# Multi-head attention with layer norms and residual, then gated feed-forward

A Trainium2 kernel in raw Bass, and a series of changes to it. Each change is traced through the code, then its result is given.

`attention_pass` runs one turn per batch element, and every engine walks the same 32 steps of a turn in its own queue. In a step PE forms scores, score blocks for the row maxima, contexts and pieces of the q, k, v and o projections; the projections formed inside a turn pass through the single PSUM bank `side`, counted by `side_full` and `side_free`. SP copies the two fp16 parts of q and k from `qkT` into the stacks `q_st` and `k_st`, and moves contexts and denominators between `ctx_odd`, `ctx_raw` and `den`. ScalarE takes exponentials and reciprocals, VectorE reduces maxima and drains banks, and GpSimd multiplies contexts by inverted denominators, adds residuals and rounds feed-forward weights. Only explicit semaphore counts order the engines, and the last turn already loads feed-forward tiles into space that the attention tiles give up.

## The inputs

The reference program's inputs, by name, type and shape:

~~~text
L0_attn_hidden_states: float32 [8, 512, 512]
L0_attn_Wq: float32 [512, 512]
L0_attn_bq: float32 [512]
L0_attn_Wk: float32 [512, 512]
L0_attn_bk: float32 [512]
L0_attn_Wv: float32 [512, 512]
L0_attn_bv: float32 [512]
L0_attn_Wo: float32 [512, 512]
L0_attn_bo: float32 [512]
L0_ffn_gate_w: float32 [512, 1536]
L0_ffn_up_w: float32 [512, 1536]
L0_ffn_down_w: float32 [1536, 512]
L0_ffn_gate_scale: float32 [1536]
L0_ffn_up_scale: float32 [1536]
L0_ffn_down_scale: float32 [512]
~~~

## The kernel

This version passes the check below. Parts that the changes do not touch are left out, as marked.

~~~python
from contextlib import ExitStack
import concourse.bass as bass
from concourse import mybir
F32 = mybir.dt.float32
F32R = mybir.dt.float32r
F16 = mybir.dt.float16
BF16 = mybir.dt.bfloat16
I32 = mybir.dt.int32
ALU = mybir.AluOpType
ACT = mybir.ActivationFunctionType
AX = mybir.AxisListType
P = 128
NH = 32
D = 16
GH = 4
EPS = 1e-5
SETS = 4
LEAD = 28
RING = 3
UNIT = 4096.0
IDENT, SUMS, STACKS_CLEAR, ONES, CONSTS = 2, 5, 7, 8, 8
PRODUCTS = ((0, 0), (0, 1), (1, 0))
FILL = (1 + 2 * len(PRODUCTS)) * 16
PARTS = 2
MAXROWS = PARTS * 16
AGGR = 7
def aggregate(dve, *args):
    sums(dve, *args)
    spreads(dve, *args)
def sums(dve, n, T, width, stats, mean, spread, varpe, stat_done, step_done, half=0.5):
    dve.wait_ge(stat_done, n * T + T)
    dve.tensor_tensor(spread[:, 0, :], stats[:, :, 1], stats[:, :, 4], ALU.add).then_inc(step_done, 1)
    dve.tensor_tensor(spread[:, 1, :], stats[:, :, 1], stats[:, :, 4], ALU.subtract).then_inc(step_done, 1)
    dve.tensor_tensor(spread[:, 2, :], stats[:, :, 2], stats[:, :, 5], ALU.add).then_inc(step_done, 1)
def spreads(dve, n, T, width, stats, mean, spread, varpe, stat_done, step_done, half=0.5):
# ... lines 36 to 42 left out
def layer(nc, x, Wq, bq, Wk, bk, Wv, bv, Wo, bo, gate_w, up_w, down_w, gate_s, up_s, down_s, out):
    with ExitStack() as ctx:
        B, S, H = x.shape
        middle = nc.dram_tensor("middle_rows", [B + 1, S, H], F32, kind="Internal").ap()
        ident = ctx.enter_context(nc.sbuf_tensor("ident", [P, P], F32))
# ... lines 48 to 53 left out
def ffn_tiles(nc, ctx, B, S, H, I):
    T = S // P
    KC = H // P
    F = I // P
    sb = lambda name, shape, dt=F32: ctx.enter_context(nc.sbuf_tensor(name, shape, dt))
    ps = lambda name, shape: ctx.enter_context(nc.psum_tensor(name, shape, F32))
    sem = lambda name: ctx.enter_context(nc.semaphore(name))
# ... lines 61 to 95 left out
def attention_pass(nc, ctx, block, ident, x, Wq, bq, Wk, bk, Wv, bv, Wo, bo, ffn_weights, ffn_scales, middle):
    B, S, H = x.shape
    T = S // P
    KC = H // P
    G = NH // GH
    O = G // 2
    STEPS = G * T
    turns = ExitStack()
    sb = lambda name, shape, dt=F32: turns.enter_context(nc.sbuf_tensor(name, shape, dt))
    keep = lambda name, shape, dt=F32: ctx.enter_context(nc.sbuf_tensor(name, shape, dt, side="right"))
    ps = lambda name, shape: turns.enter_context(nc.psum_tensor(name, shape, F32))
    sem = lambda name: ctx.enter_context(nc.semaphore(name))
    w_h = {n: (keep if n == "o" else sb)(f"w{n}_high", [P, KC, H], F32R) for n in "qkvo"}
    w_l = {n: (keep if n == "o" else sb)(f"w{n}_low", [P, KC, H], F32R) for n in "qkvo"}
    b_qk = keep("bias_qk", [P, 2, O])
    bv_rows = sb("bias_v_rows", [P, H])
    bo_rows = keep("bias_o_rows", [P, H])
    minus_half = keep("minus_half", [P, T])
    x_rows = sb("x_rows", [P, T, H])
    x_res = keep("x_residual", [P, 2, H])
    y = keep("y", [P, T, H])
    xT_h = sb("xT_high", [P, KC, S], F32R)
    xT_l = sb("xT_low", [P, KC, S], F32R)
    qkT = sb("qkT", [P, 4, S], F16)
    b_row, b_turned = y[0:1, 0:2, :], y[0:1, 2:4, :]
    shift = sb("channel_shift", [P, H])
    shift_bits = sb("channel_shift_bits", [P, H], I32)
    factor = sb("channel_factors", [P, 2, H], I32)
    zeros = sb("zeros", [32, 2, S], F16)
    ones = sb("ones", [P, P], F32R)
    v_one = sb("v_around_ones", [P, 2, T, NH // 2, 3, D])
    q_st = sb("q_stack", [P, SETS * 2, S], F16)
    k_st = sb("k_stack", [P, SETS * 2, S], F16)
    probs = sb("probs", [P, 2, GH, S])
    cT_h = keep("ctxT_high", [P, O, S], F32R)
# ... lines 131 to 166 left out
    ln_offset = {n: sem(f"ln_{n}_offset") for n in ("in", "out")}
    xn_ready = sem("xn_ready")
    side_full = sem("side_full")
    side_free = sem("side_free")
    xTh = sem("xT_high_ready")
    v_half = sem("v_half_copied")
    rot_full = sem("rot_full")
    rot_free = sem("rot_free")
    qk_h = sem("qk_high_ready")
    stack_in = [sem(f"stack_in{i}") for i in range(SETS)]
    max_step = sem("max_high_ready")
    m_in = [sem(f"max_rows_in{i}") for i in range(2)]
    st_full = sem("scores_full")
    p_full = sem("probs_ready")
    pv_done = sem("contexts_added")
    c0_out = sem("even_contexts_read")
    c1_out = sem("odd_contexts_read")
    den_even = sem("denominators_even_in")
    den_odd = sem("denominators_odd_in")
    ctx_in = sem("contexts_odd_in")
    den_ln = sem("denominators_ln")
    den_rec = sem("denominators_inverted")
# ... lines 189 to 198 left out
    MAXIMA = NH * T
    XT0 = 13
    def maximum(i):
        g, k = divmod(i, GH * T)
        return "s", g, k // (2 * T) * 2 + 1 - k % 2, k // 2 % T
    def rot_start(lo, hi):
        for i in range(lo, hi):
            yield maximum(i), 0
            if i == GH * T + 3:
                yield ("t", 0), 0
# ... lines 209 to 222 left out
    def probs_free(s):
        return PROBS0 + s - RING + 1
# ... lines 225 to 233 left out
    NEXT = 17
# ... lines 235 to 240 left out
    SIDES = len(side_order)
    START_BANKS = (side, cps, work[2])
    b_square = xT_l[0:1, 0:2, :]
    q_size = ctx_raw[:, 0, :]
    def side_step(b, n):
        what, i, lo, hi = side_steps.get(n, (None, 0, 0, 0))
        later = b + of_next(n)
        if b == 0 and n == 0:
            lo = 0
        return (what, i, lo, hi, later) if ((what, i), later) in side_at else (None, 0, 0, 0, 0)
    def side_end(b, n):
        item = side_ends.get(n)
        return (item, b + of_next(n)) if item and (item, b + of_next(n)) in side_at else None
    def of_next(n):
        return 1 if n >= NEXT else 0
    def filled(n, g):
        return (n * (G // SETS) + g // SETS + 1) * FILL
    def slots(g):
        s = g % SETS
        return slice(s * 2, s * 2 + 2)
    MAGIC_AT, SUM_AT, BIG_AT, ROUND_AT, STORE_AT = (
        (6, 10, 14, 20, 26), (7, 11, 15, 23, 29), (8, 12, 16, 24, 30), (9, 13, 18, 25, 31), (10, 14, 19, 26, 31))
    gate_w, up_w, down_w = ffn_weights
    I = gate_w.shape[1]
    gate_d = nc.dram_tensor("gate_rounded", [H, I], F16, kind="Internal").ap()
    up_d = nc.dram_tensor("up_rounded", [H, I], F16, kind="Internal").ap()
    down_d = nc.dram_tensor("down_rounded", [I, H], F16, kind="Internal").ap()
# ... lines 268 to 281 left out
    def job_at(steps, b, n):
        j = b * len(steps) + steps.index(n) if n in steps else len(jobs)
        return j if j < len(jobs) else None
    turns.close()
    ffn = ffn_tiles(nc, ctx, B, S, H, I)
    XS = 1024.0
    DOWN_PARTS = 4
# ... lines 289 to 294 left out
    def _(sp):
        def load_weight(n, W, slot):
            dst = probs[:, slot]
            if n == "o":
                v = W.rearrange("(o e j d) n -> j e d o n", o=O, e=2, j=GH)
                for j in range(GH):
                    for e in range(2):
                        lo = 32 * j + D * e
                        sp.dma_start(dst[lo:lo + D, :, :], v[j, e]).then_inc(w_in[n], 16)
            else:
                sp.dma_start(dst, W.rearrange("(c p) n -> p c n", p=P)).then_inc(w_in[n], 16)
        def load_x(n):
            sp.dma_start(x_rows[:], x[n % B].rearrange("(t p) h -> p t h", p=P)).then_inc(x_in, 16)
        load_x(0)
        for i, bias in enumerate((bq, bk)):
            sp.dma_start(b_row[:, i, :], bias.rearrange("(a n) -> a n", a=1)).then_inc(b_rows_in, 16)
        load_weight("q", Wq, 0)
        load_weight("k", Wk, 1)
# ... lines 313 to 315 left out
        sp.wait_ge(k_clear, 1)
        for r in range(PARTS):
            sp.dma_start(k_st[3 + 4 * r:P:64, :, :], q_st[2 * r:2 * r + 2, :, :]).then_inc(units_in, 16)
        sp.wait_ge(b_scaled, 2 * O)
        for i in range(2):
            sp.dma_start(b_qk[:, i, :], b_turned[:, i, :], allow_slow_non_contiguous=True).then_inc(b_in, 16)
        sp.wait_ge(w_split, 1)
        load_weight("v", Wv, 0)
        sp.wait_ge(units_in, PARTS * 16)
        def fill(n, g):
            half = slice(64 * (g % 2), 64 * (g % 2) + 64)
            sp.dma_start(q_st[3:P:4, slots(g), :], zeros[:]).then_inc(stack_in[g % SETS], 16)
            sp.wait_ge(side_free, side_at[("q", g // 2), n] + 1)
            for r, (part, _) in enumerate(PRODUCTS):
                sp.dma_start(q_st[r:P:4, slots(g), :], qkT[half, part, :]).then_inc(stack_in[g % SETS], 16)
            sp.wait_ge(side_free, side_at[("k", g // 2), n] + 1)
            for r, (_, part) in enumerate(PRODUCTS):
                sp.dma_start(k_st[r:P:4, slots(g), :], qkT[half, 2 + part, :]).then_inc(stack_in[g % SETS], 16)
        def max_rows(n, g):
            sp.wait_ge(rot_free, rot_at[("t", g), n] + 1)
            for r in range(PARTS):
                sp.dma_start(q_st[3 + 4 * r:P:64, slots(g), :], max_part[:, g % 2, r, :]).then_inc(m_in[g % 2], 16)
        def send_rows(n, t):
            sp.wait_ge(r_ready, (n - 1) * T + t + 1)
            sp.dma_start(middle[n, t * P:t * P + P, :], y[:, t, :]).then_inc(rows_out, 16)
        def load_residual(n, t):
            if t >= 2:
                sp.wait_ge(r_ready, (n - 1) * T + t - 1)
            sp.dma_start(x_res[:, t % 2, :], x[n - 1, t * P:t * P + P, :]).then_inc(res_in[t % 2], 16)
        def denominators_even(k):
# ... lines 346 to 349 left out
            for j in range(GH):
                lo = 2 * D * j
                sp.dma_start(den[lo:lo + D, slot, :], ctx_raw[lo + D:lo + 2 * D, slot, :]).then_inc(den_even, 16)
        def contexts_together(k):
            slot = k % O % 2
            sp.wait_ge(c1_out, k + 1)
            for j in range(GH):
                lo = 2 * D * j
                sp.dma_start(den[lo + D:lo + 2 * D, slot, :], ctx_odd[lo:lo + D, :]).then_inc(den_odd, 16)
            sp.wait_ge(den_even, (k + 1) * GH * 16)
            for j in range(GH):
                lo = 2 * D * j
                sp.dma_start(ctx_raw[lo + D:lo + 2 * D, slot, :], ctx_odd[lo + D:lo + 2 * D, :]).then_inc(ctx_in, 16)
        fill(0, 0)
        fill(0, 1)
# ... lines 365 to 367 left out
        def load_raw(j):
            sp.dma_start(w_raws[j % 2], jobs[j][0]).then_inc(raw_in[j % 2], 16)
# ... lines 370 to 374 left out
        def turn(b, last):
            for n in range(STEPS):
                if n % T == 0:
                    later, g = divmod(n // T + SETS - 1, G)
                    if b + later < B:
                        if b * STEPS + n:
                            sp.wait_ge(st_full, GH * (b * STEPS + n))
                        fill(b + later, g)
                if n % 8 == 5:
                    denominators_even(b * O + n // 8)
                if n % 8 == 1 and b * O + n // 8:
                    contexts_together(b * O + n // 8 - 1)
                if n % T == 1:
                    later, g = divmod(n // T + 1, G)
                    if b + later < B:
                        max_rows(b + later, g)
                if n == 6 and b:
                    load_residual(b, 0)
                    load_residual(b, 1)
                if n == 23 and b:
                    load_residual(b, 2)
                    load_residual(b, 3)
                    send_rows(b, 0)
                    send_rows(b, 1)
                if n == 27 and b:
                    send_rows(b, 2)
                    send_rows(b, 3)
                j = job_at(STORE_AT, b, n)
                if j is not None:
                    sp.wait_ge(quant, j + 1)
                    sp.dma_start(jobs[j][1], w_out).then_inc(quant_out, 16)
                    if j + 2 < len(jobs):
                        load_raw(j + 2)
                if n == 14 and last:
                    sp.wait_ge(side_free, side_at[("k", KC - 1), b] + 1)
                    sp.wait_ge(rot_free, rot_at[("x", T - 1), b] + 1)
                    sp.wait_ge(rows_out, T * 16)
                    sp.dma_start(ffn.x_rows[:], middle[1].rearrange("(t p) h -> p t h", p=P)).then_inc(ffn.x_in, 16)
                    sp.wait_ge(quant_out, len(jobs) * 16)
                    gate_s, up_s, down_s = ffn_scales
                    sp.dma_start(ffn.gs_in[:], gate_s.rearrange("(f p) -> p f", p=P), allow_slow_non_contiguous=True).then_inc(ffn.s_in, 16)
                    sp.dma_start(ffn.us_in[:], up_s.rearrange("(f p) -> p f", p=P), allow_slow_non_contiguous=True).then_inc(ffn.s_in, 16)
                    sp.dma_start(ffn.ds_rows[:], down_s.partition_broadcast(P)).then_inc(ffn.s_in, 16)
                if last and 15 <= n < 15 + 2 * KC:
                    name, c = ("gate", "up")[(n - 15) // KC], (n - 15) % KC
                    rows, dst = ((gate_d, ffn.gate_q), (up_d, ffn.up_q))[(n - 15) // KC]
                    sp.dma_start(dst[:, c, :], rows[c * P:c * P + P, :]).then_inc(ffn.w_in[name], 16)
                if last and 23 <= n < 23 + DOWN_PARTS:
                    part = ffn.F // DOWN_PARTS
                    blocks = slice((n - 23) * part, (n - 23) * part + part)
                    sp.dma_start(ffn.down_in[:, blocks, :], down_d.rearrange("(f p) h -> p f h", p=P)[:, blocks, :]).then_inc(ffn.w_in["down"], 16)
                if n == 18 and b + 2 < B:
                    sp.wait_ge(rot_full, rot_at[("x", T - 1), b + 1] + 1)
                    load_x(b + 2)
        for b in range(0, B - 1):
            turn(b, False)
        turn(B - 1, True)
        contexts_together(B * O - 1)
        load_residual(B, 0)
        load_residual(B, 1)
        def last_rows():
            for t in range(T):
                if t < T - 2:
                    load_residual(B, t + 2)
                send_rows(B, t)
            sp.wait_ge(rows_out, B * T * 16)
        shared.last_rows = last_rows
    @block.gpsimd
    def _(pool):
        def inverse_std(name, n):
            a = norms[name]
            pool.wait_ge(ln_step[name], (n + 1) * AGGR)
            pool.tensor_tensor(a["rstd"][:], a["varpe"][:], minus_half[:], ALU.pow).then_inc(ln_rstd[name], 1)
            pool.wait_ge(ln_rstd[name], n + 1)
            pool.tensor_tensor(a["offset"][:], a["mean"][:], a["rstd"][:], ALU.mult).then_inc(ln_offset[name], 1)
# ... lines 450 to 459 left out
        pool.wait_ge(const_a, 3)
        inverse_std("in", 0)
        def times_reciprocal(k, o):
            pool.wait_ge(den_rec, k + 1)
            pool.tensor_tensor(den[:, o % 2, :], den[:, o % 2, :], rec[:], ALU.mult).then_inc(den_one, 1)
        def normalise(k, o, last_use):
            if last_use is not None:
                pool.wait_ge(side_full, last_use)
            pool.wait_ge(den_two, k + 1)
            pool.wait_ge(ctx_in, (k + 1) * GH * 16)
            pool.tensor_tensor(den[:, o % 2, :], den[:, o % 2, :], rec[:], ALU.mult).then_inc(den_fine, 1)
            pool.wait_ge(den_fine, k + 1)
            pool.tensor_tensor(cT_h[:, o, :], ctx_raw[:, o % 2, :], den[:, o % 2, :], ALU.mult).then_inc(c_h, 1)
            pool.wait_ge(c_h, k + 1)
            pool.tensor_tensor(ctx_raw[:, o % 2, :], ctx_raw[:, o % 2, :], den[:, o % 2, :], ALU.mult).then_inc(c_norm, 1)
            pool.wait_ge(c_norm, k + 1)
            pool.tensor_tensor(cT_l[:, o, :], ctx_raw[:, o % 2, :], cT_h[:, o, :].bitcast(F32), ALU.subtract).then_inc(c_l, 1)
        def weight_sum(j):
            pool.wait_ge(magic, j + 1)
            w_raw = w_raws[j % 2]
            pool.tensor_tensor(w_raw, w_raw, w_magic, ALU.add).then_inc(summed, 1)
            pool.wait_ge(summed, j + 1)
            pool.tensor_tensor(w_raw, w_raw, w_magic, ALU.subtract).then_inc(rounded, 1)
        def weight_round(j):
            pool.wait_ge(big, j + 1)
            pool.tensor_tensor(w_magic, w_magic, w_magic, ALU.subtract).then_inc(not_number, 1)
            pool.wait_ge(not_number, j + 1)
            if j:
                pool.wait_ge(quant_out, j * 16)
            pool.tensor_tensor(w_out, w_raws[j % 2], w_magic, ALU.add).then_inc(quant, 1)
        def add_residual(n, t):
            pool.wait_ge(yn_ready, (n - 1) * T + t + 1)
            pool.wait_ge(res_in[t % 2], ((n - 1) * 2 + t // 2 + 1) * 16)
            pool.tensor_tensor(y[:, t, :], y[:, t, :], x_res[:, t % 2, :], ALU.add).then_inc(r_ready, 1)
        pool.wait_ge(factor_step, 4)
        pool.wait_ge(b_rows_in, 32)
        for i in range(2):
            for o in range(O):
                row, by = (a.rearrange("p (g u e d) -> p g e d u", g=2, u=2, e=2)
                           for a in (b_row[0:1, i, o * P:o * P + P], factor[0:1, i, o * P:o * P + P].bitcast(F32)))
                dst = b_turned[:, i, :].rearrange("p (g e d u o) -> p o g e d u", g=2, e=2, u=2, o=O)[:, o]
                pool.tensor_tensor(dst, row, by, ALU.mult).then_inc(b_scaled, 1)
        for c in range(KC):
            pool.wait_ge(w_high, 3 * KC + c + 1)
            pool.tensor_tensor(w_l["o"][:, c, :], probs[:, 1, c, :], w_h["o"][:, c, :].bitcast(F32), ALU.subtract).then_inc(o_low, 1)
        pool.wait_ge(const_a, CONSTS)
        def turn(b, last):
            for n in range(STEPS):
                if n == 2 and b:
                    times_reciprocal(b * O - 1, O - 1)
                if n == 3 and b:
                    normalise(b * O - 1, O - 1, None)
                if n == 5 and not last:
                    inverse_std("in", b + 1)
                if n == 10:
                    times_reciprocal(b * O, 0)
                if n == 16:
                    normalise(b * O, 0, side_at[("o", T - 1), b] + 1 if b else None)
                if n == 19 and b:
                    inverse_std("out", b - 1)
                if n == 20:
                    times_reciprocal(b * O + 1, 1)
                if n == 21:
                    normalise(b * O + 1, 1, None)
                if n == 22 and b:
                    add_residual(b, 0)
                    add_residual(b, 1)
                if n == 25 and b:
                    add_residual(b, 2)
                    add_residual(b, 3)
                if n == 26:
                    times_reciprocal(b * O + 2, 2)
                if n == (28 if last else 27):
                    normalise(b * O + 2, 2, None)
                j = job_at(SUM_AT, b, n)
                if j is not None:
                    weight_sum(j)
                j = job_at(ROUND_AT, b, n)
                if j is not None:
                    weight_round(j)
                if last and n == 27:
                    pool.wait_ge(ffn.ln_step["in"], AGGR)
                    pool.tensor_tensor(ffn.norms["in"]["rstd"][:], ffn.norms["in"]["varpe"][:], minus_half[:], ALU.pow).then_inc(ffn.ln_rstd["in"], 1)
# ... lines 543 to 550 left out
    def _(act):
        act.sem_inc(p_full, PROBS0)
        act.preload_act_table_set("natural_log_exp_and_others")
        def squares(n):
            i = "qk".index(n)
            act.wait_ge(w_in[n], 16)
            for c in range(KC):
                act.activation((cT_h, cT_l)[i][:, c, :], probs[:, i, c, :], ACT.Square).then_inc(squared, 1)
        def weight_high(n):
            i = "qkvo".index(n)
            if n in "vo":
                act.wait_ge(w_in[n], 128 if n == "o" else 16)
            for c in range(KC):
                src, dst = probs[:, i % 2, c, :], w_h[n][:, c, :]
                if n in "qk":
                    act.wait_ge((q_scaled, k_scaled)[i], c + 1)
                    src = src.rearrange("p (a u e d) -> p a e d u", u=2, e=2, d=D)
                    dst = dst.rearrange("p (a e d u) -> p a e d u", u=2, e=2, d=D)
                act.copy(dst, src).then_inc(w_high, 1)
        def side_high(n, item, at):
            what, i = item
            if what not in "qk":
                return
            bank = START_BANKS[at % 3] if n == 0 and item in ahead else side
            act.wait_ge(side_full, at + 1)
            for g in (2 * i - 2, 2 * i - 1):
                if g >= 0:
                    act.wait_ge(stack_in[g % SETS], filled(n, g))
                elif n > 0:
                    act.wait_ge(stack_in[g % SETS], filled(n - 1, g + G))
            part = 2 * "qk".index(what)
            act.activation(qkT[:, part, :], bank[:], ACT.Identity, bias=b_qk[:, part // 2, i:i + 1]).then_inc(qk_h, 1)
        def turned_high(n, t):
            p = rot_at[("x", t), n]
            act.wait_ge(rot_full, p + 1)
            act.copy(xT_h[:, :, t * P:t * P + P], rot[p % RING][:].rearrange("p (c t) -> p c t", c=KC)).then_inc(xTh, 1)
        def normalise(name, rows, done, n, t):
            act.wait_ge(ln_offset[name], n + 1)
            act.activation(rows[:, t, :], rows[:, t, :], ACT.Identity, bias=norms[name]["offset"][:, t:t + 1],
                           scale=norms[name]["rstd"][:, t:t + 1]).then_inc(done, 1)
        def contexts_even(b, o):
            act.wait_ge(pv_done, PV0 + b * STEPS + (2 * o + 1) * T)
            if b * O + o > 1:
                act.wait_ge(c_l, b * O + o - 1)
            act.copy(ctx_raw[:, o % 2, :], cps[:]).then_inc(c0_out, 1)
        def contexts_odd(k):
            act.wait_ge(pv_done, PV0 + (2 * k + 2) * T)
            if k > 0:
                act.wait_ge(ctx_in, k * GH * 16)
                act.wait_ge(den_odd, k * GH * 16)
            act.copy(ctx_odd[:], cps[:]).then_inc(c1_out, 1)
# ... lines 602 to 607 left out
        def invert_back(k):
            act.wait_ge(den_ln, k + 1)
            act.activation(rec[:], rec[:], ACT.Exp, scale=-1.0).then_inc(den_rec, 1)
        def refine(k, o):
            act.wait_ge(den_one, k + 1)
            act.activation(den[:, o % 2, :], den[:, o % 2, :], ACT.Identity, bias=two[:], scale=-1.0).then_inc(den_two, 1)
        act.wait_ge(b_rows_in, 32)
        act.activation(b_square, b_row[:], ACT.Square, scale=(H + 3.0) ** -0.5).then_inc(b_squared, 1)
# ... lines 616 to 630 left out
        act.wait_ge(const_a, CONSTS)
        def turn(b, last):
            for n in range(STEPS):
                g, c = divmod(n, T)
                before = side_end(b, n - 1)
                if XT0 <= n < XT0 + T and not last:
                    turned_high(b + 1, n - XT0)
                if before:
                    side_high(before[1], before[0], side_at[before])
                inverted = {2: b * O - 1, 10: b * O, 20: b * O + 1, 26: b * O + 2}.get(n, -1)
                refined = {3: b * O - 1, 11: b * O, 21: b * O + 1, 28 if last else 27: b * O + 2}.get(n, -1)
                act.wait_ge(pv_done, PV0 + b * STEPS + n - 1)
                for j in range(GH):
                    act.wait_ge(st_full, b * (GH * STEPS) + GH * n + j + 1)
                    act.activation(probs[:, n % 2, j, :], work[(b * (GH * STEPS) + GH * n + j) % RING][:], ACT.Exp, scale=float(D) ** -0.5).then_inc(p_full, 1)
                    if j == 1 and inverted >= 0:
                        invert(inverted, inverted % O)
                    if j == 1 and refined >= 0:
                        refine(refined, refined % O)
                    if j == 3 and inverted >= 0:
                        invert_back(inverted)
                if n % 8 == 0 and b * O + n // 8:
                    contexts_odd(b * O + n // 8 - 1)
                if n % 8 == 4:
                    contexts_even(b, n // 8)
                if n in (6, 7, 8, 9) and not last:
                    normalise("in", x_rows, xn_ready, b + 1, n - 6)
                if 20 <= n < 20 + T and b:
                    normalise("out", y, yn_ready, b - 1, n - 20)
                j = job_at(BIG_AT, b, n)
                if j is not None:
                    act.wait_ge(rounded, j + 1)
                    act.mul(w_magic, w_raws[j % 2], 1.1 * 2.0 ** 119).then_inc(big, 1)
                if last and n >= STEPS - T:
                    p = rot_at[("f", n - STEPS + T), b]
                    toks = slice((n - STEPS + T) * P, (n - STEPS + T) * P + P)
                    act.wait_ge(rot_full, p + 1)
                    act.mul(ffn.xT_h[:, 0, :, toks], rot[p % RING][:].rearrange("p (c t) -> p c t", c=KC), XS).then_inc(ffn.xTh, 1)
# ... lines 669 to 676 left out
    def _(dve):
# ... lines 678 to 681 left out
        def weight_low(n):
            i = "qkvo".index(n)
            for c in range(KC):
# ... lines 685 to 689 left out
                last = dve.tensor_tensor(dst, src, high, ALU.subtract)
            last.then_inc(w_split, 1)
        def stats(name, rows, t):
            dve.bn_stats(norms[name]["stats"][:, t, :], rows[:, t, :]).then_inc(ln_stat[name], 1)
        def moments(name, n, parts=(sums, spreads)):
            a = norms[name]
            for part in parts:
                part(dve, n, T, H, a["stats"], a["mean"], a["spread"], a["varpe"], ln_stat[name], ln_step[name], -0.5)
        def normalise(name, rows, done, n, t):
            if t == 0:
                dve.wait_ge(ln_rstd[name], n + 1)
            dve.tensor_scalar(rows[:, t, :], rows[:, t, :], norms[name]["mean"][:, t:t + 1],
                              norms[name]["rstd"][:, t:t + 1], ALU.add, ALU.mult).then_inc(done, 1)
        def take(n, item):
            what, i = item
            at = side_at[item, n]
            bank = START_BANKS[at % 3] if n == 0 and item in ahead else side
            if what == "v":
                dve.wait_ge(side_full, at + 1)
                for e in range(2):
                    dst = v_one[:, n % 2, i, :, 2 * e, :].rearrange("p (a j) d -> p a j d", j=GH)
                    src, bias = (a.rearrange("p (a e j d) -> p e a j d", e=2, j=GH, d=D)[:, e] for a in (bank[:], bv_rows[:]))
                    dve.tensor_tensor(dst, src, bias, ALU.add).then_inc((v_half, side_free)[e], 1)
            elif what == "o":
                take_out(at, n, i)
            else:
                k = (n * O + i) * 2 + "qk".index(what)
                part = 2 * "qk".index(what)
                dve.wait_ge(qk_h, k + 1)
                dve.scalar_tensor_tensor(qkT[:, part + 1, :], bank[:], b_qk[:, part // 2, i:i + 1], qkT[:, part, :],
                                         ALU.add, ALU.subtract).then_inc(side_free, 1)
        def take_out(at, n, t):
            dve.wait_ge(side_full, at + 1)
            if n > 1:
                dve.wait_ge(rows_out, (n - 1) * T * 16)
            dve.tensor_tensor(y[:, t, :], (ffn.acc[:, t, :] if n == B else side[:]), bo_rows[:], ALU.add).then_inc(side_free, 1)
        def reduce_maxima(n, item):
            p = rot_at[item, n]
            bank = rot[p % RING]
            if item[0] == "s":
                _, g, j, qc = item
                at = j % 2 * 2 * T + j // 2 * T + qc
                dve.wait_ge(rot_full, p + 1)
                dve.tensor_reduce(maxima[:, g % 2, at:at + 1], bank[:], AX.X, ALU.max).then_inc(rot_free, 1)
            elif item[0] == "x":
                toks = slice(item[1] * P, item[1] * P + P)
                dve.wait_ge(xTh, n * T + item[1] + 1)
                dve.tensor_tensor(xT_l[:, :, toks], bank[:].rearrange("p (c t) -> p c t", c=KC),
                                  xT_h[:, :, toks].bitcast(F32), ALU.subtract).then_inc(rot_free, 1)
            elif item[0] == "f":
                toks = slice(item[1] * P, item[1] * P + P)
                dve.wait_ge(ffn.xTh, item[1] + 1)
                dve.scalar_tensor_tensor(ffn.xT_l[:, 0, :, toks], bank[:].rearrange("p (c t) -> p c t", c=KC), XS,
                                         ffn.xT_h[:, 0, :, toks], ALU.mult, ALU.subtract).then_inc(rot_free, 1)
            else:
                g = item[1]
                rows = bank[0:GH * T, 0:P]
                dve.wait_ge(rot_full, p + 1)
                dve.wait_ge(m_in[g % 2], MAX0 + (n * (G // 2) + g // 2) * MAXROWS)
                dve.tensor_scalar(max_part[:, g % 2, 0, :], rows, 1.0 / UNIT, None, ALU.mult).then_inc(max_step, 1)
                dve.wait_ge(max_step, n * G + g + 1)
                dve.scalar_tensor_tensor(max_part[:, g % 2, 1, :], rows, 1.0 / UNIT, max_part[:, g % 2, 0, :],
                                         ALU.mult, ALU.subtract).then_inc(rot_free, 1)
        def channel_factors():
            dve.wait_ge(q_size_out, 1)
            dve.wait_ge(sizes_full, 2)
            dve.tensor_tensor(shift[:], work[1][:].bitcast(I32), q_size.bitcast(I32), ALU.subtract).then_inc(factor_step, 1)
            dve.wait_ge(factor_step, 1)
            dve.tensor_scalar(shift_bits[:], shift[:], 2.0 ** -25, None, ALU.mult).then_inc(factor_step, 1)
# ... lines 759 to 772 left out
        def reductions(lo, hi):
            for part, n in rot_start(lo, hi):
                reduce_maxima(n, part)
# ... lines 776 to 804 left out
        def turn(b, last):
            for n in range(STEPS):
                items = rot_step(b, n)
                before = side_end(b, n - 1)
                if last and n == 26:
                    first_rows()
                if last and n == 27:
                    dve.wait_ge(ffn.ln_rstd["in"], 1)
                    for t in range(T):
                        dve.tensor_scalar(ffn.x_rows[:, t, :], ffn.x_rows[:, t, :], ffn.norms["in"]["mean"][:, t:t + 1],
                                          ffn.norms["in"]["rstd"][:, t:t + 1], ALU.subtract, ALU.mult).then_inc(ffn.xn_ready, 1)
                k = -1
                for item, of in items:
                    reduce_maxima(of, item)
                    if item[0] == "x":
                        continue
                    k += 1
                    if k == 0 and before:
                        take(before[1], before[0])
                    if k == 1 and before and before[0][0] == "o":
                        dve.wait_ge(side_free, side_at[before] + 1)
                        stats("out", y, before[0][1])
                    if n in (0, 2) and k in (1, 2) and not last:
                        t = n + k - 1
                        if t == 0:
                            dve.wait_ge(x_in, (b + 2) * 16)
                        stats("in", x_rows, t)
                    if n in (3, 4) and k == 1 and not last:
                        moments("in", b + 1, ((sums, spreads)[n - 3],))
                    if n in (18, 19) and k == 1 and b:
                        moments("out", b - 1, ((sums, spreads)[n - 18],))
                if last and n >= STEPS - DOWN_PARTS:
                    part, i = ffn.F // DOWN_PARTS, n - STEPS + DOWN_PARTS
                    dve.wait_ge(ffn.w_in["down"], DOWN_PARTS * 16)
                    for f in range(i * part, (i + 1) * part):
                        dve.tensor_copy(ffn.down_q[:, f, :], ffn.down_in[:, f, :]).then_inc(ffn.down_ready, 1)
                j = job_at(MAGIC_AT, b, n)
                if j is not None:
                    dve.wait_ge(raw_in[j % 2], (j // 2 + 1) * 16)
                    if j:
                        dve.wait_ge(quant, j)
                    dve.tensor_scalar(w_magic.bitcast(I32), w_raws[j % 2].bitcast(I32), 0x7F800000, None, ALU.bitwise_and).then_inc(power, 1)
                    dve.wait_ge(power, j + 1)
                    dve.tensor_scalar(w_magic, w_magic, 2.0 ** -6, 1.5 * 2.0 ** 20, ALU.max, ALU.mult).then_inc(magic, 1)
# ... lines 849 to 851 left out
        def last_out():
            for t in range(T):
                take_out(SIDES + t, B, t)
                dve.wait_ge(side_free, SIDES + t + 1)
                stats("out", y, t)
            moments("out", B - 1)
        def last_normalise():
            for t in range(T):
                normalise("out", y, yn_ready, B - 1, t)
# ... lines 861 to 863 left out
    def _(pe):
        pe.sem_inc(pv_done, PV0)
        pe.wait_ge(const_a, IDENT)
        def product(out, left, right, first, last):
            for i, (a, c) in enumerate(((0, 0), (1, 0), (0, 1))):
                mm = pe.matmul(out, left[a], right[c], start=first and i == 0, stop=last and i == 2)
            return mm
        def side_piece(at, n, item, c):
# ... lines 872 to 875 left out
            if c == 0 and behind > 0 and n < B:
                pe.wait_ge(side_free, behind)
            if c == 0 and item == ("q", 0):
                pe.wait_ge(rot_free, rot_at[("x", T - 1), n] + 1)
# ... lines 880 to 893 left out
        def rot_item(n, item):
# ... lines 895 to 898 left out
            if item[0] == "s":
                _, g, j, qc = item
                if j == 1 and qc == 0:
                    pe.wait_ge(stack_in[g % SETS], filled(n, g))
                s = (g % SETS) * 2 + j // 2
                half = slice(64 * (j % 2), 64 * (j % 2) + 64)
# ... lines 905 to 928 left out
        def contexts(b, n):
            g, c = divmod(n, T)
            pe.wait_ge(p_full, PROBS0 + (b * STEPS + n + 1) * GH)
            if g == 0:
                pe.wait_ge(side_free, side_at[("v", c), b] + 1)
            if c == 0:
                if g % 2:
# ... lines 936 to 948 left out
        def whole(what, i):
            if i == 0:
                pe.wait_ge(w_split, "qkv".index(what) + 1)
            for c in range(KC):
                side_piece(side_at[(what, i), 0], 0, (what, i), c)
        def maxima_products(lo, hi):
            for part, n in rot_start(lo, hi):
                rot_item(n, part)
# ... lines 957 to 974 left out
        maxima_products(16, LEAD)
        pe.wait_ge(side_free, side_at[("v", 1), 0] + 1)
        pe.wait_ge(o_low, KC)
        pe.wait_ge(const_a, CONSTS)
        def turn(b, last):
            for n in range(STEPS):
                items = rot_step(b, n)
                what, i, lo, hi, later = side_step(b, n)
                if items and items[0][0][0] == "x":
                    rot_item(items[0][1], items[0][0])
                    items = items[1:]
                beside = GH if len(items) >= GH else 0
                for u in range(2):
                    for j in range(2 * u, 2 * u + 2):
                        score(b, n, j)
                        if beside:
                            rot_item(items[j][1], items[j][0])
                    if u == 0 and b * STEPS + n:
                        contexts(*divmod(b * STEPS + n - 1, STEPS))
                for c in range(lo, hi):
                    side_piece(side_at[(what, i), later], later, (what, i), c)
                for item, of in items[beside:]:
                    rot_item(of, item)
# ... lines 998 to 1001 left out
        def last_blocks():
            pe.wait_ge(side_free, SIDES)
            pe.wait_ge(c1_out, B * O)
            for t in range(T):
# ... lines 1006 to 1009 left out
def ffn_pass(nc, ctx, block, shared, ident, middle, out):
    B, S, H = out.shape
    T = S // P
    KC = H // P
    XS = shared.XS
    f = shared.ffn
    F = f.F
# ... lines 1017 to 1021 left out
    TURN = F - 2
    sem = lambda name: ctx.enter_context(nc.semaphore(name))
# ... lines 1024 to 1038 left out
        def load_x(n):
            if n:
                sp.wait_ge(xT_full, n * KC)
            else:
                sp.wait_ge(shared.rot_full, shared.rot_items)
            sp.dma_start(x_rows[:], middle[n + 2].rearrange("(t p) h -> p t h", p=P)).then_inc(x_in, 16)
# ... lines 1045 to 1059 left out
    def _(pool):
        def inverse_std(name, n):
            pool.wait_ge(ln_step[name], (n + 1) * AGGR)
            pool.tensor_tensor(norms[name]["rstd"][:], norms[name]["varpe"][:], shared.minus_half[:], ALU.pow).then_inc(ln_rstd[name], 1)
        def batch(b, first):
            for f in range(F):
# ... lines 1066 to 1074 left out
                pool.wait_ge(fh, b * F + f + 1)
                pool.tensor_tensor(fuse_l[:, f % 2, :], fuse[:, f % 2, :], fuse_h[:, f % 2, :].bitcast(F32), ALU.subtract).then_inc(fl, 1)
        batch(0, True)
        for b in range(1, B):
# ... lines 1079 to 1081 left out
    def _(act):
        def x_high(n):
            for c in range(KC):
                act.wait_ge(xT_full, (n - 1) * KC + c + 1)
                act.mul(xT_h[:, n % 2, c, :], ring[:, c // 2, c % 2, :], XS).then_inc(xTh, 1)
        def batch(b, first):
            for f in range(F):
                k = b * F + f
                act.wait_ge(gu_full, k * 2 + 1)
                act.activation(gate[:, f % 2, :], ring[:, f % 2, 0, :], ACT.Silu, scale=gs[:, f:f + 1]).then_inc(silu, 1)
                act.wait_ge(fused, k + 1)
                if not first or f >= 2:
# ... lines 1094 to 1103 left out
    def _(dve):
        def stats(name, rows, n):
            for t in range(T):
                if name == "out":
                    dve.wait_ge(y_ready, n * T + t + 1)
                dve.bn_stats(norms[name]["stats"][:, t, :], rows[:, t, :]).then_inc(ln_stat[name], 1)
        def moments(name, n):
            a = norms[name]
            aggregate(dve, n, T, H, a["stats"], a["mean"], a["spread"], a["varpe"], ln_stat[name], ln_step[name])
        def normalise(name, rows, done, n):
            dve.wait_ge(ln_rstd[name], n + 1)
            for t in range(T):
                dve.tensor_scalar(rows[:, t, :], rows[:, t, :], norms[name]["mean"][:, t:t + 1],
                                  norms[name]["rstd"][:, t:t + 1], ALU.subtract, ALU.mult).then_inc(done, 1)
        def add_residual(n):
            dve.wait_ge(res_in, (n + 1) * 16)
            for t in range(T):
                dve.wait_ge(yn_ready, n * T + t + 1)
                dve.tensor_tensor(y[:, t, :], y[:, t, :], x_res[:, t, :], ALU.add).then_inc(r_ready, 1)
        def x_low(n):
            for c in range(KC):
                dve.wait_ge(xTh, n * KC + c + 1)
                dve.scalar_tensor_tensor(xT_l[:, n % 2, c, :], ring[:, c // 2, c % 2, :], XS, xT_h[:, n % 2, c, :],
                                         ALU.mult, ALU.subtract).then_inc(xTl, 1)
        def batch(b, first):
            for f in range(F):
# ... lines 1130 to 1172 left out
    def _(pe):
# ... lines 1174 to 1181 left out
        def gate_up(b, f, first):
            k = b * F + f
            if first and f == 0:
                pe.wait_ge(w_in["gate"], KC * 16)
                pe.wait_ge(w_in["up"], KC * 16)
                pe.wait_ge(shared.rot_free, shared.rot_items)
            elif f == 0:
# ... lines 1189 to 1193 left out
            for w, weight in enumerate((gate_q, up_q)):
# ... lines 1195 to 1198 left out
                mm.then_inc(gu_full, 1)
        def down(b, f, first):
            if first and f == 0:
                pe.wait_ge(f_down_ready, F)
                pe.wait_ge(shared.side_free, shared.side_items)
            elif f == 0:
                pe.wait_ge(y_ready, b * T)
# ... lines 1206 to 1228 left out
_INS = ['L0_attn_hidden_states', 'L0_attn_Wq', 'L0_attn_bq', 'L0_attn_Wk', 'L0_attn_bk', 'L0_attn_Wv', 'L0_attn_bv',
        'L0_attn_Wo', 'L0_attn_bo', 'L0_ffn_gate_w', 'L0_ffn_up_w', 'L0_ffn_down_w', 'L0_ffn_gate_scale',
        'L0_ffn_up_scale', 'L0_ffn_down_scale']
def kernel(**inputs):
# ... lines 1233 to 1237 left out
    for name in _INS:
        a = np.ascontiguousarray(inputs[name])
        arrays[f"in_{name}"] = a
        args.append(nc.dram_tensor(f"in_{name}", a.shape, mybir.dt.from_np(a.dtype), kind="ExternalInput").ap())
    shape = inputs[_INS[0]].shape
    out = nc.dram_tensor("out_rows", shape, F32, kind="ExternalOutput").ap()
# ... lines 1244 to 1247 left out
~~~

## The check

Each version is built for the chip and then run in the instruction-level simulator with its race detector on. The run must end, and the outputs must be finite and agree with the reference within bounds. A version can fail by a data race (a PSUM bank conflict among them), a semaphore race, a deadlock, NaN or inf, wrong values, a read of memory that it has not written, or a refusal by the build. The simulator fills memory that was never written with NaN and refuses most reads of bytes that still belong to an earlier tile.

## Change 1, to the kernel above

This one passes the check and is taken as given; a later change starts from it.

~~~diff
--- before.py
+++ after.py
@@ -253,8 +253,19 @@
         return (item, b + of_next(n)) if item and (item, b + of_next(n)) in side_at else None
     def of_next(n):
         return 1 if n >= NEXT else 0
+    FIRST_QK = 4
+    def in_turn(n, item):
+        return n > 0 or item not in ahead
+    def qk_number(n, item):
+        return (n * O + item[1]) * 2 + "qk".index(item[0]) - FIRST_QK
     def filled(n, g):
         return (n * (G // SETS) + g // SETS + 1) * FILL
+    def refilled(engine, n, i):
+        for g in (2 * i - 2, 2 * i - 1):
+            if g >= 0:
+                engine.wait_ge(stack_in[g % SETS], filled(n, g))
+            elif n > 0:
+                engine.wait_ge(stack_in[g % SETS], filled(n - 1, g + G))
     def slots(g):
         s = g % SETS
         return slice(s * 2, s * 2 + 2)
~~~

## Change 2, on top of change 1

~~~diff
--- before.py
+++ after.py
@@ -117,6 +117,7 @@
     xT_h = sb("xT_high", [P, KC, S], F32R)
     xT_l = sb("xT_low", [P, KC, S], F32R)
     qkT = sb("qkT", [P, 4, S], F16)
+    qk_sum = sb("qk_sum", [P, S])
     b_row, b_turned = y[0:1, 0:2, :], y[0:1, 2:4, :]
     shift = sb("channel_shift", [P, H])
     shift_bits = sb("channel_shift_bits", [P, H], I32)
@@ -173,6 +174,8 @@
     rot_full = sem("rot_full")
     rot_free = sem("rot_free")
     qk_h = sem("qk_high_ready")
+    qk_high = sem("qk_high_rounded")
+    qk_l = sem("qk_low_ready")
     stack_in = [sem(f"stack_in{i}") for i in range(SETS)]
     max_step = sem("max_high_ready")
     m_in = [sem(f"max_rows_in{i}") for i in range(2)]
@@ -333,13 +336,18 @@
         sp.wait_ge(w_split, 1)
         load_weight("v", Wv, 0)
         sp.wait_ge(units_in, PARTS * 16)
+        def parts_made(n, item):
+            if in_turn(n, item):
+                sp.wait_ge(qk_l, qk_number(n, item) + 1)
+            else:
+                sp.wait_ge(side_free, side_at[item, n] + 1)
         def fill(n, g):
             half = slice(64 * (g % 2), 64 * (g % 2) + 64)
             sp.dma_start(q_st[3:P:4, slots(g), :], zeros[:]).then_inc(stack_in[g % SETS], 16)
-            sp.wait_ge(side_free, side_at[("q", g // 2), n] + 1)
+            parts_made(n, ("q", g // 2))
             for r, (part, _) in enumerate(PRODUCTS):
                 sp.dma_start(q_st[r:P:4, slots(g), :], qkT[half, part, :]).then_inc(stack_in[g % SETS], 16)
-            sp.wait_ge(side_free, side_at[("k", g // 2), n] + 1)
+            parts_made(n, ("k", g // 2))
             for r, (_, part) in enumerate(PRODUCTS):
                 sp.dma_start(k_st[r:P:4, slots(g), :], qkT[half, 2 + part, :]).then_inc(stack_in[g % SETS], 16)
         def max_rows(n, g):
@@ -514,8 +522,18 @@
             pool.wait_ge(w_high, 3 * KC + c + 1)
             pool.tensor_tensor(w_l["o"][:, c, :], probs[:, 1, c, :], w_h["o"][:, c, :].bitcast(F32), ALU.subtract).then_inc(o_low, 1)
         pool.wait_ge(const_a, CONSTS)
+        def parts(n, item):
+            number, part = qk_number(n, item), 2 * "qk".index(item[0])
+            pool.wait_ge(side_free, side_at[item, n] + 1)
+            refilled(pool, n, item[1])
+            pool.tensor_copy(qkT[:, part, :], qk_sum[:]).then_inc(qk_high, 1)
+            pool.wait_ge(qk_high, number + 1)
+            pool.tensor_tensor(qkT[:, part + 1, :], qk_sum[:], qkT[:, part, :], ALU.subtract).then_inc(qk_l, 1)
         def turn(b, last):
             for n in range(STEPS):
+                before = side_end(b, n - 1)
+                if before and before[0][0] in "qk":
+                    parts(before[1], before[0])
                 if n == 2 and b:
                     times_reciprocal(b * O - 1, O - 1)
                 if n == 3 and b:
@@ -584,12 +602,13 @@
                 return
             bank = START_BANKS[at % 3] if n == 0 and item in ahead else side
             act.wait_ge(side_full, at + 1)
-            for g in (2 * i - 2, 2 * i - 1):
-                if g >= 0:
-                    act.wait_ge(stack_in[g % SETS], filled(n, g))
-                elif n > 0:
-                    act.wait_ge(stack_in[g % SETS], filled(n - 1, g + G))
             part = 2 * "qk".index(what)
+            if in_turn(n, item):
+                if qk_number(n, item) > 0:
+                    act.wait_ge(qk_l, qk_number(n, item))
+                act.activation(qk_sum[:], bank[:], ACT.Identity, bias=b_qk[:, part // 2, i:i + 1]).then_inc(side_free, 1)
+                return
+            refilled(act, n, i)
             act.activation(qkT[:, part, :], bank[:], ACT.Identity, bias=b_qk[:, part // 2, i:i + 1]).then_inc(qk_h, 1)
         def turned_high(n, t):
             p = rot_at[("x", t), n]
@@ -830,7 +849,7 @@
                     if item[0] == "x":
                         continue
                     k += 1
-                    if k == 0 and before:
+                    if k == 0 and before and before[0][0] in "vo":
                         take(before[1], before[0])
                     if k == 1 and before and before[0][0] == "o":
                         dve.wait_ge(side_free, side_at[before] + 1)
~~~

For `q` and `k` items other than those of turn 0 in `ahead`, ScalarE now writes biased sums to the new `qk_sum`, and GpSimd instead of ScalarE and VectorE makes both parts in `qkT`. Two things are to be checked: whether `side_free`, raised by ScalarE and VectorE, still rises in the order of `side_at`, and whether `qk_l` counts from `qk_number` order every write and read of `qk_sum` and `qkT`.

For such an item, ScalarE waits `act.wait_ge(side_full, at + 1)`, writes `qk_sum` and adds one to `side_free`. VectorE keeps v and o behind the same count of `side_full`, and the guard `before[0][0] in "vo"` stops it from counting q and k again. All these items pass through the one bank `side`, and PE holds the next item's first piece behind `pe.wait_ge(side_free, behind)`. An item is counted before its successor is full, whichever engine reads it.

`qk_number` starts at (0 * 4 + 2) * 2 - 4 = 0 for `("q", 2)`. ScalarE overwrites `qk_sum` for number m only at `qk_l` m, after subtraction m - 1, its last reader. GpSimd waits for the sum, then `refilled` waits for all seven transfers of each of the two fills that read the old `qkT`. `qk_high` separates its copy from its subtraction, and SP reads at `qk_l` m + 1.

In the last turn `fill(b, 6)` at step 12 has awaited `("k", 3)`, so GpSimd is done with `qk_sum` before step 14 loads into released space.

Verdict: it passes the check.

Result: the version passed the check.

## Change 3, on top of change 2

~~~diff
--- before.py
+++ after.py
@@ -344,10 +344,10 @@
         def fill(n, g):
             half = slice(64 * (g % 2), 64 * (g % 2) + 64)
             sp.dma_start(q_st[3:P:4, slots(g), :], zeros[:]).then_inc(stack_in[g % SETS], 16)
-            parts_made(n, ("q", g // 2))
+            sp.wait_ge(side_free, side_at[("q", g // 2), n] + 1)
             for r, (part, _) in enumerate(PRODUCTS):
                 sp.dma_start(q_st[r:P:4, slots(g), :], qkT[half, part, :]).then_inc(stack_in[g % SETS], 16)
-            parts_made(n, ("k", g // 2))
+            sp.wait_ge(side_free, side_at[("k", g // 2), n] + 1)
             for r, (_, part) in enumerate(PRODUCTS):
                 sp.dma_start(k_st[r:P:4, slots(g), :], qkT[half, 2 + part, :]).then_inc(stack_in[g % SETS], 16)
         def max_rows(n, g):
~~~

In `fill`, the two calls of `parts_made` are replaced by direct waits on `side_free` at the item's `side_at` position plus one. Two things are to be checked: whether the count of `side_free` for an item in `ahead` covers both of its parts in `qkT`, and whether for every other item that count implies that GpSimd's `parts` has finished writing `qkT`.

For an item of turn 0 in `ahead`, ScalarE writes the high part and raises `qk_h`; VectorE's `take` waits for that, writes `qkT[:, part + 1, :]` and raises `side_free` on that write. The count of `side_at` plus one covers both parts there.

For every other q or k item `side_free` is raised by ScalarE's activation into `qk_sum`, which leaves `qkT` alone. GpSimd's `parts` starts from that same count, passes `refilled`, copies the high part and raises `qk_high`, then subtracts for the low part and raises `qk_l`. The first such item is `("q", 2)`, number (0 * 4 + 2) * 2 - 4 = 0, first used by `fill` for group 4 in step 4 of turn 0.

SP's waits there are `st_full` at 16, the scores of steps 0 to 3, and `side_free`. Its first q transfer reads `qkT[half, 0, :]` with no order against `pool.tensor_copy(qkT[:, part, :], qk_sum[:])`. That is a data race, and on a chip the stack can take the preceding block's channels. The k wait has the same fault, but its transfers follow the q transfers.

Verdict: it fails with a data race.

Result: the version failed with a data race.

~~~text
RaceCondition: Single-core race (core 0)
READ(qkT) without proper synchronization with prior op WRITE(qkT) which is Pool instruction #28, but this READ is only synchronized with Pool instructions through #27. The current op is SDMA packets on HWDGE queue of SP (qSPDynamicHW) engines 0,1,2,3,4,5,6,7,8,9,10,11,12,13,14,15 (#56 on engine 0).
Prior Instruction I-1698 :  PL TensorCopy wait:S[stack_in3]>=112 out=[dt.float16@qkT_set:[[2048, 128], [1, 512]]] in=[dt.float32@qk_sum_set:[[512, 128], [1, 512]]]  update:S[qk_high_rounded]++1
Current Instruction I-127 :  SP DMACopy wait:S[side_free]>=9 out=[dt.float16@q_stack_set:[[16384, 32], [512, 2], [1, 512]]] in=[dt.float16@qkT_set:[[2048, 64], [1, 1], [1, 512]]] queue=qSPDynamicHW mode=Copy oob_is_err=True cce_op=AluOpType.bypass single_packet=False ant_dge_precooked=False  update:S[stack_in0]+=16
~~~

## Change 4, to the kernel above

~~~diff
--- before.py
+++ after.py
@@ -391,12 +391,12 @@
                 if n == 6 and b:
                     load_residual(b, 0)
                     load_residual(b, 1)
-                if n == 23 and b:
+                if n == (26 if last else 23) and b:
                     load_residual(b, 2)
                     load_residual(b, 3)
                     send_rows(b, 0)
                     send_rows(b, 1)
-                if n == 27 and b:
+                if n == (30 if last else 27) and b:
                     send_rows(b, 2)
                     send_rows(b, 3)
                 j = job_at(STORE_AT, b, n)
@@ -411,6 +411,7 @@
                     sp.wait_ge(rows_out, T * 16)
                     sp.dma_start(ffn.x_rows[:], middle[1].rearrange("(t p) h -> p t h", p=P)).then_inc(ffn.x_in, 16)
                     sp.wait_ge(quant_out, len(jobs) * 16)
+                if n == 18 and last:
                     gate_s, up_s, down_s = ffn_scales
                     sp.dma_start(ffn.gs_in[:], gate_s.rearrange("(f p) -> p f", p=P), allow_slow_non_contiguous=True).then_inc(ffn.s_in, 16)
                     sp.dma_start(ffn.us_in[:], up_s.rearrange("(f p) -> p f", p=P), allow_slow_non_contiguous=True).then_inc(ffn.s_in, 16)
~~~

In the last turn, the SP queue issues the later residual loads and the row stores three steps later, and the three scale loads at step 18 instead of 14. Two things are to be checked: whether nothing SP awaits before step 26 depends on GpSimd passing `res_in` in `add_residual`, and whether no wait on `ffn.s_in` holds up work that SP needs to reach step 18.

In the last turn GpSimd stops in `add_residual(b, 2)` at its step 25, on `res_in` from SP's step 26. SP's last `fill` is group 7 at step 16. At step 25 `contexts_together(b * O + 2)` awaits `den_even` from SP's own step 21 and `c1_out` from ScalarE's step 24, which needs `ctx_in` of SP's step 17. `max_rows(b, 7)` awaits `rot_free`: with 28 maxima led and four beside each step's scores, all 128 are through by step 24, and VectorE awaits GpSimd's step 27 only at its own step 27. At step 26 SP needs `r_ready` for row blocks 0 and 1, which GpSimd gave at step 22. The residuals then land, GpSimd goes on, and step 30 finds its rows ready.

The printed work of the other engines on feed-forward tiles begins with `first_rows` in VectorE's step 26, then GpSimd's step 27 and ScalarE's step 28. SP reaches step 18 through `fill(b, 7)`, `contexts_together(b * O + 1)` and `max_rows(b, 5)`, whose counts come from steps up to 17.

Verdict: it passes the check.

Result: the version passed the check.
